# Gated feed-forward with per-sequence LoRA, then FP8-grid quantised linear layers

A Trainium2 kernel in raw Bass, and a series of changes to it. Each change is traced through the code, then its result is given.

The kernel processes 4096 tokens as eight tiles of 512, in two phases that run on five queues ordered only by semaphores. In the first phase each tile passes through eleven chunks of a gated feed-forward with gathered LoRA weights. The scalar engine makes high parts, the vector engine subtracts to get low parts, the tensor engine adds three products per term, and the result goes to `c0_dram`. The second phase rescales and rounds that result, applies three further linear layers with a second LoRA and a group-wise quantisation, and stores `out`. Most buffers have one or two copies, so a semaphore count must show that the last reader of a copy has finished before it is rewritten.

## The inputs

The reference program's inputs, by name, type and shape:

~~~text
x: float32 [128, 32, 512]
itok_B_2_6: int32 [128]
itok_B_0_23: int32 [128]
L0_cond_W_gate: float32 [1376, 512]
L0_cond_W_up: float32 [1376, 512]
L0_cond_W_down: float32 [512, 1376]
L0_cond_A_gate: float32 [1, 16, 16, 512]
L0_cond_B_gate: float32 [1, 16, 1376, 16]
L0_cond_A_up: float32 [1, 16, 16, 512]
L0_cond_B_up: float32 [1, 16, 1376, 16]
L0_cond_A_down: float32 [1, 16, 16, 1376]
L0_cond_B_down: float32 [1, 16, 512, 16]
L0_ffn_W: float32 [512, 512]
L0_ffn_b: float32 [512]
L1_cond_W: float32 [512, 512]
L1_cond_b: float32 [512]
L1_cond_lora_As: float32 [32, 512, 16]
L1_cond_lora_Bs: float32 [32, 16, 512]
L1_ffn_W: float32 [512, 512]
L1_ffn_bias: float32 [512]
~~~

## The kernel

This version passes the check below. Parts that the changes do not touch are left out, as marked.

~~~python
from contextlib import ExitStack
import numpy as np
import concourse.bass as bass
from concourse import mybir
P = 128
BATCH, SEQ, H = 128, 32, 512
N = BATCH * SEQ
KC = H // P
F = 1376
FC = -(-F // P)
TOK = 512
TILES = N // TOK
RANK = 16
GB = P // RANK
GTOK = GB * SEQ
GROUPS = TOK // GTOK
TB = TOK // SEQ
R0, R1 = 16, 32
GU = 2 * KC * P
WCOL = GU + H
BCOL = 2 * P
HCOL = GU + GROUPS * BCOL
QG = 32
NQ = H // QG
E4M3_MAX = 448.0
SUBNORMAL = 2.0 ** -6
ROUND4 = 1.5 * 2.0 ** 20
EXP_BITS = 0x7F800000
# ... lines 29 to 31 left out
I32 = mybir.dt.int32
U32 = mybir.dt.uint32
ACT = mybir.ActivationFunctionType
ALU = mybir.AluOpType
AX = mybir.AxisListType.X
def need(engine, semaphore, value):
    if isinstance(value, int) and value <= 0:
        return
    engine.wait_ge(semaphore, value)
def need_first(engine, semaphore, value, passed):
    if isinstance(value, int) and value <= 0:
        return
    engine.wait_ge(semaphore, value)
    engine.sem_inc(passed, 1)
def build(nc, xT, idx0, idx1, rep0, rep1, rankcol, masks, ident, Wc, Bgu, Agu, Ad, Bd, W0, b0, W1, b1,
          A1, B1, Wq, bq, out):
    c0_dram = nc.dram_tensor("c0_dram", (TILES, P, KC * TOK), F32).ap()
    ctx = ExitStack()
    phase_a, phase_b = ExitStack(), ExitStack()
    def sem(name):
        return ctx.enter_context(nc.semaphore(name))
    def sbuf(scope, name, shape, dtype=F32):
        return scope.enter_context(nc.sbuf_tensor(name, shape, dtype))
    with ctx:
        bank = [ctx.enter_context(nc.psum_tensor(f"bank{i}", [P, 512], F32)) for i in range(8)]
# ... lines 57 to 117 left out
        gv = [sbuf(phase_b, f"gv{i}", [P, NQ, QG]) for i in range(2)]
        gm = [sbuf(phase_b, f"gm{i}", [P, NQ, QG]) for i in range(2)]
        xq = [sbuf(phase_b, f"xq{i}", [P, H]) for i in range(4)]
        xqT_hi = sbuf(phase_b, "xqT_hi", [P, KC, TOK], F32R)
        xqT_lo = sbuf(phase_b, "xqT_lo", [P, KC, TOK], F32R)
        out_sb = sbuf(phase_b, "out_sb", [P, KC, TOK])
        wsc = sbuf(phase_b, "wsc", [P, KC, NQ])
        winv = sbuf(phase_b, "winv", [P, KC, NQ])
        phase_b.close()
        s_pool_passed, s_sp_passed = sem("s_pool_passed"), sem("s_sp_passed")
        s_const = sem("s_const")
        s_rows = sem("s_rows")
        s_now = sem("s_now")
        s_win = [sem(f"s_win{f}") for f in range(FC)]
        s_xin = sem("s_xin")
        s_agin = sem("s_agin")
        s_adin = sem("s_adin")
        s_bin = [sem(f"s_bin{i}") for i in range(2)]
        s_bdin = sem("s_bdin")
        s_xh, s_xl = sem("s_xh"), sem("s_xl")
        s_agh, s_agl = sem("s_agh"), sem("s_agl")
        s_hh, s_hl = sem("s_hh"), sem("s_hl")
        s_dh, s_dl = sem("s_dh"), sem("s_dl")
        s_bdh, s_bdl = sem("s_bdh"), sem("s_bdl")
        s_tm = sem("s_tm")
        s_th, s_tl = sem("s_th"), sem("s_tl")
        s_silu = sem("s_silu")
        s_act = sem("s_act")
        s_ah, s_al = sem("s_ah"), sem("s_al")
        s_c0 = sem("s_c0")
        s_cout = sem("s_cout")
# ... lines 149 to 160 left out
        s_cin, s_xbin, s_a1in, s_b1in = sem("s_cin"), sem("s_xbin"), sem("s_a1in"), sem("s_b1in")
        s_now1 = sem("s_now1")
        s_a1h, s_a1l, s_b1h, s_b1l = sem("s_a1h"), sem("s_a1l"), sem("s_b1h"), sem("s_b1l")
        s_qv, s_qe, s_qm, s_qs, s_q0 = sem("s_qv"), sem("s_qe"), sem("s_qm"), sem("s_qs"), sem("s_q0")
        s_f0, s_f0t, s_x1, s_x1h, s_x1l = sem("s_f0"), sem("s_f0t"), sem("s_x1"), sem("s_x1h"), sem("s_x1l")
        s_t1, s_t1m, s_t1h, s_t1l = sem("s_t1"), sem("s_t1m"), sem("s_t1h"), sem("s_t1l")
        s_c1, s_cev, s_cam, s_cgs, s_cgi = sem("s_c1"), sem("s_cev"), sem("s_cam"), sem("s_cgs"), sem("s_cgi")
        s_cv, s_ce, s_cm, s_cs, s_cq, s_xq = (sem("s_cv"), sem("s_ce"), sem("s_cm"), sem("s_cs"), sem("s_cq"),
                                              sem("s_xq"))
        s_tr, s_trh, s_trl = sem("s_tr"), sem("s_trh"), sem("s_trl")
# ... lines 171 to 174 left out
        def f32(ap):
            return ap.bitcast(F32)
        def bin_count(t, f):
            per = (FC + 1) // 2 if f % 2 == 0 else FC // 2
            return t * (32 * per) + 32 * (f // 2 + 1)
        block = ctx.enter_context(nc.Block())
        @block.sync
        def _(sp):
            def load_weights(f):
                sp.dma_start(w_raw[:, f, :], Wc[f]).then_inc(s_win[f], 16)
            def load_tile(t):
                need(sp, s_xl, t * KC)
                sp.dma_start(x_raw[:], xT[:, :, bass.ds(t * TOK, TOK)].rearrange("k p n -> p k n")).then_inc(s_xin, 16)
            def load_a(t, dst, src, semaphore, adapters):
                with sp.Fori(0, TB) as j:
                    r = sp.value_load(idx0_sb[0:1, bass.ds(t * TB + j, 1)] if adapters == R0 else
                                      idx1_sb[0:1, bass.ds(t * TB + j, 1)], min_val=0, max_val=adapters - 1)
                    sp.dma_start(dst[:, bass.ds(j, 1)], src[bass.ds(r, 1)].rearrange("o p c -> p o c"))\
                      .then_inc(semaphore, 16)
            def tile_a(t, first):
                load_tile(t)
                need_first(sp, s_agl, t * KC, s_sp_passed)
                load_a(t, ag_raw[:].rearrange("p j a k r -> p j (a k r)"), Agu, s_agin, R0)
                if first:
                    for f in range(FC):
                        load_weights(f)
                need_first(sp, s_dl, t * FC, s_sp_passed)
                load_a(t, ad_raw[:].rearrange("p j f r -> p j (f r)"), Ad, s_adin, R0)
                if not first:
                    store_c0(t - 1)
            def store_c0(t):
                sp.wait_ge(s_c0, t + 1)
                sp.dma_start(c0_dram[bass.ds(t, 1)].rearrange("o p c -> p o c"),
                             c0_sb[:].rearrange("p k (o n) -> p o (k n)", o=1)).then_inc(s_cout, 16)
            sp.dma_start(idx0_sb[:], idx0).then_inc(s_const, 16)
            sp.dma_start(idx1_sb[:], idx1).then_inc(s_const, 16)
            sp.dma_start(rep_sb[:, 0, :], rep0).then_inc(s_const, 16)
            sp.dma_start(rep_sb[:, 1, :], rep1).then_inc(s_const, 16)
            sp.dma_start(rank_sb[:], rankcol).then_inc(s_const, 16)
            sp.dma_start(mask_sb[:], masks).then_inc(s_const, 16)
            sp.dma_start(bias0[:], b0).then_inc(s_const, 16)
            sp.dma_start(biasq[:], bq).then_inc(s_const, 16)
            sp.wait_ge(s_const, 8 * 16)
            tile_a(0, True)
            with sp.Fori(1, TILES) as t:
                tile_a(t, False)
            store_c0(TILES - 1)
# ... lines 222 to 229 left out
            def load_b(t):
                if isinstance(t, int) and t == 0:
                    sp.wait_ge(s_preph, 2)
                need(sp, s_qv, t)
                sp.dma_start(c_raw[:].rearrange("p k (o n) -> p o (k n)", o=1),
                             c0_dram[bass.ds(t, 1)].rearrange("o p c -> p o c")).then_inc(s_cin, 16)
                if isinstance(t, int) and t == 0:
                    sp.wait_ge(s_prep, 9)
                need(sp, s_x1, t * KC)
                sp.dma_start(xb_raw[:], xT[:, :, bass.ds(t * TOK, TOK)].rearrange("k p n -> p k n")).then_inc(s_xbin, 16)
                need_first(sp, s_a1l, t, s_sp_passed)
                load_a(t, a1_raw[:].rearrange("p j k r -> p j (k r)"), A1, s_a1in, R1)
            def store_out(t):
                for m in range(KC):
                    sp.wait_ge(s_oe, t * KC + m + 1)
                    sp.dma_start(out[m, :, bass.ds(t * TOK, TOK)], out_sb[:, m, :]).then_inc(s_store, 16)
            load_b(0)
            load_b(1)
            with sp.Fori(0, TILES - 2) as t:
                load_b(t + 2)
                store_out(t)
            store_out(TILES - 2)
            store_out(TILES - 1)
            sp.wait_ge(s_store, TILES * KC * 16)
        @block.gpsimd
        def _(pool):
            def gather(dst, src, column, semaphore, element_offset=0):
                pool.indirect_dma_start(dst, None, src, bass.IndirectOffsetOnAxis(ap=row_now[:, column:column + 1], axis=0),
                                        element_offset=element_offset).then_inc(semaphore, 16)
            def tile_a(t):
                need(pool, s_bin[0], t * (32 * ((FC + 1) // 2)))
                need(pool, s_bin[1], t * (32 * (FC // 2)))
                need(pool, s_bdin, t * 32)
                nc.gpsimd.tensor_copy(row_now[:], row_sb[:, 0, bass.ds(t * GROUPS, GROUPS)]).then_inc(s_now, 1)
                need_first(pool, s_now, t + 1, s_pool_passed)
                for f in range(FC):
                    need_first(pool, s_hl, t * FC + (f - 1 if f >= 2 else -f), s_pool_passed)
                    for g in range(GROUPS):
                        gather(b_raw[f % 2][:, g * BCOL:(g + 1) * BCOL], Bgu, g, s_bin[f % 2], f * R0 * RANK * BCOL)
                    if f == 2:
                        need_first(pool, s_bdl, t, s_pool_passed)
                        for g in range(GROUPS):
                            gather(bd_raw[:, g, :], Bd, g, s_bdin)
            pool.wait_ge(s_rows, 1)
            tile_a(0)
            with pool.Fori(1, TILES) as t:
                tile_a(t)
            pool.wait_ge(s_stat, 2)
            nc.gpsimd.partition_all_reduce(stat[:, 2:4], stat[:, 0:2], P, bass.bass_isa.ReduceOp.max).then_inc(s_red, 1)
            pool.wait_ge(s_prep, 4)
            nc.gpsimd.tensor_tensor(w0_q[:], qv[:], qm[:], ALU.subtract).then_inc(s_prepq, 1)
            pool.wait_ge(s_prep, 12)
            nc.gpsimd.tensor_tensor(qv[:], qv[:], qm[:], ALU.subtract).then_inc(s_prepq, 1)
            pool.wait_ge(s_prepq, 2)
            nc.gpsimd.tensor_tensor(qv[:].rearrange("p k (g e) -> p (k g) e", e=QG),
                                    qv[:].rearrange("p k (g e) -> p (k g) e", e=QG),
                                    wsc[:].rearrange("p k g -> p (k g)").unsqueeze(2).broadcast_to([P, KC * NQ, QG]),
                                    ALU.mult).then_inc(s_prepq, 1)
            def gather_b1(t):
                need(pool, s_b1in, t * 32)
                need(pool, s_b1l, t)
                nc.gpsimd.tensor_copy(row_now[:], row_sb[:, 1, bass.ds(t * GROUPS, GROUPS)]).then_inc(s_now1, 1)
                need_first(pool, s_now1, t + 1, s_pool_passed)
                for g in range(GROUPS):
                    gather(b1_raw[:, g, :], B1, g, s_b1in)
            def quantise0(t):
                pool.wait_ge(s_qs, t + 1)
                need(pool, s_f0, t * KC)
                nc.gpsimd.tensor_tensor(q0[:], qv[:], qm[:], ALU.subtract).then_inc(s_q0, 1)
            def x1_low(t, par):
                for m in range(KC):
                    pool.wait_ge(s_x1h, t * KC + m + 1)
                    nc.gpsimd.tensor_tensor(x1_lo[:, m, :], x1[par][:, m, :], f32(x1_hi[:, m, :]), ALU.subtract)\
                      .then_inc(s_x1l, 1)
            def group_quantise(t, b):
                pool.wait_ge(s_cs, t * 4 + b + 1)
                nc.gpsimd.tensor_tensor(gv[b % 2][:], gv[b % 2][:], gm[b % 2][:], ALU.subtract).then_inc(s_cq, 1)
                pool.wait_ge(s_cq, t * 4 + b + 1)
                need(pool, s_tr, t * 4)
                nc.gpsimd.tensor_tensor(xq[b][:].rearrange("p (g e) -> p g e", e=QG), gv[b % 2][:],
                                        gscale[b % 2][:].unsqueeze(2).broadcast_to([P, NQ, QG]), ALU.mult).then_inc(s_xq, 1)
            def tile_b(t, par, more):
                if more:
                    gather_b1(t + 1)
                    quantise0(t + 1)
                for b in range(3):
                    group_quantise(t, b)
                if more:
                    x1_low(t + 1, 1 - par)
                group_quantise(t, 3)
            gather_b1(0)
            pool.wait_ge(s_wt, KC)
            quantise0(0)
            x1_low(0, 0)
            with pool.Fori(0, TILES // 2 - 1) as u:
                tile_b(2 * u, 0, True)
                tile_b(2 * u + 1, 1, True)
            tile_b(TILES - 2, 0, True)
            tile_b(TILES - 1, 1, False)
        @block.scalar
        def _(act):
            def hi(out_ap, in_ap):
                return nc.scalar.activation(out_ap, in_ap, ACT.Identity)
            def split_a(t):
                act.wait_ge(s_agin, t * (TB * 16) + TB * 16)
                need(act, s_u, t * FC - 1)
                need(act, s_dn, t * FC - 1)
                for k in range(KC):
                    for a in range(2):
                        ins = hi(h_hi[1][:, k * 512 + a * 256:k * 512 + a * 256 + 256].rearrange("p (j r) -> p j r", j=TB),
                                 ag_raw[:, :, a, k, :])
                    ins.then_inc(s_agh, 1)
            def split_x(t):
                act.wait_ge(s_xin, t * 16 + 16)
                need(act, s_u, t * FC)
                for k in range(KC):
                    hi(x_hi[:, k, :], x_raw[:, k, :]).then_inc(s_xh, 1)
            def split_gate_up(t, f):
                act.wait_ge(s_win[f], 16)
                act.wait_ge(s_bin[f % 2], bin_count(t, f))
                if f == 1:
                    act.wait_ge(s_ta, t * 2 + 2)
                else:
                    need(act, s_u, t * FC + (f - 1 if f else 0))
                hi(h_hi[f % 2][:, g_sec], w_raw[:, f, g_sec])
                hi(h_hi[f % 2][:, b_sec], b_raw[f % 2][:]).then_inc(s_hh, 1)
            def split_down(t, f):
                if f == 0:
                    act.wait_ge(s_adin, t * (TB * 16) + TB * 16)
                need(act, s_dn, t * FC + (f - 1 if f >= 2 else -f))
                hi(h_hi[f % 2][:, d_sec], w_raw[:, f, GU:WCOL])
                hi(ad_hi[f % 2][:], ad_raw[:, :, f, :]).then_inc(s_dh, 1)
            def split_t(t, i):
                act.wait_ge(s_tm, t * 3 + i + 1)
                need(act, (s_g, s_u, s_y)[i], (t * FC, t * FC, t)[i])
                hi(t_hi[:, i, :], tokm[:, i % 2, :]).then_inc(s_th, 1)
            def evacuate_c0(t):
                act.wait_ge(s_y, t + 1)
                need(act, s_cout, t * 16)
                need(act, s_amax, t)
                for m in range(KC):
                    ins = nc.scalar.activation(c0_sb[:, m, :], bank[m][:], ACT.Identity)
                ins.then_inc(s_c0, 1)
            def tile_a(t, first):
                split_a(t)
                split_x(t)
                split_gate_up(t, 0)
                split_t(t, 0)
                split_t(t, 1)
                for f in range(FC):
                    if f + 1 < FC:
                        split_gate_up(t, f + 1)
                    act.wait_ge(s_g, t * FC + f + 1)
                    need(act, s_act, t * FC + f)
                    nc.scalar.activation(silu_sb[:], bank[5 + (2 + 2 * f) % 3][:], ACT.Silu).then_inc(s_silu, 1)
                    if f == 0 and not first:
                        evacuate_c0(t - 1)
                    split_down(t, f)
                    if f == 5:
                        act.wait_ge(s_bdin, t * 32 + 32)
                        need(act, s_y, t)
                        hi(bd_hi[:], bd_raw[:]).then_inc(s_bdh, 1)
                    act.wait_ge(s_act, t * FC + f + 1)
                    need(act, s_dn, t * FC + (f - 1 if f >= 2 else -f))
                    hi(act_hi[f % 2][:], act_sb[:]).then_inc(s_ah, 1)
                split_t(t, 2)
            act.wait_ge(s_const, 8 * 16)
            tile_a(0, True)
            with act.Fori(1, TILES) as t:
# ... lines 399 to 407 left out
            def scale_c0(t):
                act.wait_ge(s_cin, t * 16 + 16)
                need(act, s_q0, t)
                nc.scalar.activation(qv[:], c_raw[:], ACT.Identity, scale=stat[:, 6:7]).then_inc(s_qv, 1)
            def split_a1(t):
                act.wait_ge(s_a1in, t * (TB * 16) + TB * 16)
                need(act, s_t1, t)
                hi(a1_hi[:], a1_raw[:].rearrange("p j k r -> p k j r")).then_inc(s_a1h, 1)
            def split_b1(t):
                act.wait_ge(s_b1in, t * 32 + 32)
                need(act, s_c1, t * 4)
                hi(b1_hi[:], b1_raw[:]).then_inc(s_b1h, 1)
            def ffn0(t, m):
                act.wait_ge(s_f0, t * KC + m + 1)
                need(act, s_x1, t * KC + m - 1)
                nc.scalar.activation(f0_sb[m % 2][:], bank[4 + m % 2][:], ACT.Identity, bias=bias0[:, m:m + 1],
                                     scale=stat[:, 8:9]).then_inc(s_f0t, 1)
            def x1_high(t, m, par):
                act.wait_ge(s_x1, t * KC + m + 1)
                need(act, s_c1, t * 4)
                hi(x1_hi[:, m, :], x1[par][:, m, :]).then_inc(s_x1h, 1)
            def first_half(t, par):
                ffn0(t, 0)
                ffn0(t, 1)
                x1_high(t, 0, par)
                ffn0(t, 2)
                x1_high(t, 1, par)
                ffn0(t, 3)
                x1_high(t, 2, par)
                x1_high(t, 3, par)
            def split_t1(t):
                act.wait_ge(s_t1m, t + 1)
                hi(t1_hi[:], tokm[:, 0, :]).then_inc(s_t1h, 1)
            def transposed(t, b):
                act.wait_ge(s_tr, t * 4 + b + 1)
                hi(xqT_hi[:, :, b * P:(b + 1) * P], bank[b][:].rearrange("p (k n) -> p k n", k=KC)).then_inc(s_trh, 1)
            def tile_b(t, par, more):
                if more:
                    scale_c0(t + 1)
                    split_a1(t + 1)
                    first_half(t + 1, 1 - par)
                for b in range(3):
                    transposed(t, b)
                if more:
                    split_t1(t + 1)
                    split_b1(t + 1)
                transposed(t, 3)
            split_a1(0)
            act.wait_ge(s_wt, KC)
            act.wait_ge(s_prepq, 3)
            scale_c0(0)
            first_half(0, 0)
            split_t1(0)
            split_b1(0)
            with act.Fori(0, TILES // 2 - 1) as u:
                tile_b(2 * u, 0, True)
                tile_b(2 * u + 1, 1, True)
            tile_b(TILES - 2, 0, True)
            tile_b(TILES - 1, 1, False)
        @block.vector
        def _(dve):
            def lo(out_ap, in_ap, hi_ap):
                return nc.vector.tensor_tensor(out_ap, in_ap, f32(hi_ap), ALU.subtract)
            dve.wait_ge(s_const, 8 * 16)
            nc.vector.tensor_scalar(row_sb[:], rep_sb[:], float(RANK), rank_sb[:, 0:1], ALU.mult, ALU.add).then_inc(s_rows, 1)
            def split_a(t):
                for k in range(KC):
                    dve.wait_ge(s_agh, t * KC + k + 1)
                    for a in range(2):
                        sec = slice(k * 512 + a * 256, k * 512 + a * 256 + 256)
                        ins = lo(h_lo[1][:, sec].rearrange("p (j r) -> p j r", j=TB), ag_raw[:, :, a, k, :],
                                 h_hi[1][:, sec].rearrange("p (j r) -> p j r", j=TB))
                    ins.then_inc(s_agl, 1)
            def split_x(t):
                for k in range(KC):
                    dve.wait_ge(s_xh, t * KC + k + 1)
                    lo(x_lo[:, k, :], x_raw[:, k, :], x_hi[:, k, :]).then_inc(s_xl, 1)
            def split_gate_up(t, f):
                dve.wait_ge(s_hh, t * FC + f + 1)
                lo(h_lo[f % 2][:, g_sec], w_raw[:, f, g_sec], h_hi[f % 2][:, g_sec])
                lo(h_lo[f % 2][:, b_sec], b_raw[f % 2][:], h_hi[f % 2][:, b_sec]).then_inc(s_hl, 1)
            def split_down(t, f):
                dve.wait_ge(s_dh, t * FC + f + 1)
                lo(h_lo[f % 2][:, d_sec], w_raw[:, f, GU:WCOL], h_hi[f % 2][:, d_sec])
                lo(ad_lo[f % 2][:], ad_raw[:, :, f, :], ad_hi[f % 2][:]).then_inc(s_dl, 1)
            def mask_t(t, i):
                if i < 2:
                    dve.wait_ge(s_ta, t * 2 + i + 1)
                else:
                    dve.wait_ge(s_td, t + 1)
                need(dve, s_tl, t * 3 + (i - 1 if i == 2 else -i))
                nc.vector.tensor_tensor(tokm[:, i % 2, :], (bank[5], bank[6], bank[4])[i][:], mask_sb[:, 0, :], ALU.mult)\
                  .then_inc(s_tm, 1)
            def split_t(t, i):
                dve.wait_ge(s_th, t * 3 + i + 1)
                lo(t_lo[:, i, :], tokm[:, i % 2, :], t_hi[:, i, :]).then_inc(s_tl, 1)
            def magnitude(t):
                dve.wait_ge(s_c0, t + 1)
                nc.vector.tensor_reduce(amax_sb[:, bass.ds(t, 1)], c0_sb[:].rearrange("p k n -> p (k n)"), AX, ALU.max,
                                        apply_absolute_value=True).then_inc(s_amax, 1)
            def tile_a(t, first):
                split_a(t)
                split_x(t)
                split_gate_up(t, 0)
                mask_t(t, 0)
                mask_t(t, 1)
                split_t(t, 0)
                split_t(t, 1)
                for f in range(FC):
                    if f + 1 < FC:
                        split_gate_up(t, f + 1)
                    if f == 0 and not first:
                        magnitude(t - 1)
                    split_down(t, f)
                    dve.wait_ge(s_silu, t * FC + f + 1)
                    dve.wait_ge(s_u, t * FC + f + 1)
                    need(dve, s_ah, t * FC + f)
                    need(dve, s_al, t * FC + f)
                    nc.vector.tensor_tensor(act_sb[:], silu_sb[:], bank[5 + (3 + 2 * f) % 3][:], ALU.mult).then_inc(s_act, 1)
                    if f == 5:
                        dve.wait_ge(s_bdh, t + 1)
                        lo(bd_lo[:], bd_raw[:], bd_hi[:]).then_inc(s_bdl, 1)
                    dve.wait_ge(s_ah, t * FC + f + 1)
                    lo(act_lo[f % 2][:], act_sb[:], act_hi[f % 2][:]).then_inc(s_al, 1)
                mask_t(t, 2)
                split_t(t, 2)
            tile_a(0, True)
            with dve.Fori(1, TILES) as t:
                tile_a(t, False)
            magnitude(TILES - 1)
# ... lines 538 to 540 left out
            nc.vector.tensor_reduce(stat[:, 1:2], c_raw[:].rearrange("p k n -> p (k n)"), AX, ALU.max,
                                    apply_absolute_value=True).then_inc(s_stat, 1)
            dve.wait_ge(s_red, 1)
            nc.vector.tensor_scalar(stat[:, 4:6], stat[:, 2:4], 1e-12, 1.0 / E4M3_MAX, ALU.max, ALU.mult).then_inc(s_stat, 1)
            dve.wait_ge(s_stat, 3)
            nc.vector.tensor_tensor(stat[:, 8:9], stat[:, 4:5], stat[:, 5:6], ALU.mult).then_inc(s_stat, 1)
            nc.vector.reciprocal(stat[:, 6:8], stat[:, 4:6]).then_inc(s_prep, 1)
            def magic(values, binades, semaphore, count, value_ready):
                dve.wait_ge(*value_ready)
                nc.vector.tensor_scalar(binades.bitcast(I32), values.bitcast(I32), EXP_BITS, None, ALU.bitwise_and)\
                  .then_inc(semaphore[0], 1)
                dve.wait_ge(semaphore[0], count[0])
                nc.vector.tensor_scalar(binades, binades, SUBNORMAL, ROUND4, ALU.max, ALU.mult).then_inc(semaphore[1], 1)
                dve.wait_ge(semaphore[1], count[1])
                nc.vector.tensor_tensor(values, values, binades, ALU.add).then_inc(semaphore[2], 1)
            magic(qv[:], qm[:], (s_prep,) * 3, (2, 3), (s_preph, 2))
            lo(w1_lo[:], out_sb[:], w1_hi[:]).then_inc(s_prep, 1)
            wq_groups = xb_raw[:].rearrange("p k (g e) -> p (k g) e", e=QG)
            nc.vector.tensor_reduce(wsc[:].rearrange("p k g -> p (k g)"), wq_groups, AX, ALU.max,
                                    apply_absolute_value=True).then_inc(s_prep, 1)
            dve.wait_ge(s_prep, 6)
            nc.vector.tensor_scalar(wsc[:], wsc[:], 1e-8, 1.0 / E4M3_MAX, ALU.max, ALU.mult).then_inc(s_prep, 1)
# ... lines 563 to 573 left out
            def quantise0(t):
                magic(qv[:], qm[:], (s_qe, s_qm, s_qs), (t + 1, t + 1), (s_qv, t + 1))
            def split_a1(t):
                dve.wait_ge(s_a1h, t + 1)
                lo(a1_lo[:], a1_raw[:].rearrange("p j k r -> p k j r"), a1_hi[:]).then_inc(s_a1l, 1)
            def split_b1(t):
                dve.wait_ge(s_b1h, t + 1)
                lo(b1_lo[:], b1_raw[:], b1_hi[:]).then_inc(s_b1l, 1)
            def residual0(t, par):
                dve.wait_ge(s_xbin, t * 16 + 16)
                need(dve, s_oe, t * KC - KC)
                for m in range(KC):
                    dve.wait_ge(s_f0t, t * KC + m + 1)
                    nc.vector.tensor_tensor(x1[par][:, m, :], f0_sb[m % 2][:], xb_raw[:, m, :], ALU.add).then_inc(s_x1, 1)
            def mask_t1(t):
                dve.wait_ge(s_t1, t + 1)
                need(dve, s_t1l, t)
                nc.vector.tensor_tensor(tokm[:, 0, :], bank[6][:], mask_sb[:, 1, :], ALU.mult).then_inc(s_t1m, 1)
            def split_t1(t):
                dve.wait_ge(s_t1h, t + 1)
                lo(t1_lo[:], tokm[:, 0, :], t1_hi[:]).then_inc(s_t1l, 1)
            def group_quantise(t, b):
                n = t * 4 + b
                v, m, gs = gv[b % 2], gm[b % 2], gscale[b % 2]
                dve.wait_ge(s_c1, n + 1)
                need(dve, s_cv, n)
                nc.vector.tensor_tensor(c1_sb[:].rearrange("p g e -> p (g e)"), bank[b][:], bias1[:], ALU.add)\
                  .then_inc(s_cev, 1)
                dve.wait_ge(s_cev, n + 1)
                need(dve, s_xq, n - 1 if b else n)
                nc.vector.tensor_reduce(gs[:], c1_sb[:], AX, ALU.max, apply_absolute_value=True).then_inc(s_cam, 1)
                dve.wait_ge(s_cam, n + 1)
                nc.vector.tensor_scalar(gs[:], gs[:], 1e-8, 1.0 / E4M3_MAX, ALU.max, ALU.mult).then_inc(s_cgs, 1)
                dve.wait_ge(s_cgs, n + 1)
                nc.vector.reciprocal(ginv[:], gs[:]).then_inc(s_cgi, 1)
                dve.wait_ge(s_cgi, n + 1)
                nc.vector.tensor_tensor(v[:], c1_sb[:], ginv[:].unsqueeze(2).broadcast_to([P, NQ, QG]), ALU.mult)\
                  .then_inc(s_cv, 1)
                magic(v[:], m[:], (s_ce, s_cm, s_cs), (n + 1, n + 1), (s_cv, n + 1))
            def transposed(t, b):
                dve.wait_ge(s_trh, t * 4 + b + 1)
                part = slice(b * P, (b + 1) * P)
                lo(xqT_lo[:, :, part], bank[b][:].rearrange("p (k n) -> p k n", k=KC), xqT_hi[:, :, part]).then_inc(s_trl, 1)
            def output(t, par):
                for m in range(KC):
                    dve.wait_ge(s_o, t * KC + m + 1)
                    need(dve, s_store, t * (KC * 16))
                    nc.vector.scalar_tensor_tensor(out_sb[:, m, :], bank[4 + m % 2][:], biasq[:, m:m + 1],
                                                   x1[par][:, m, :], ALU.add, ALU.add).then_inc(s_oe, 1)
            def tile_b(t, par, more):
                if more:
                    quantise0(t + 1)
                    split_a1(t + 1)
                for b in range(3):
                    group_quantise(t, b)
                if more:
                    residual0(t + 1, 1 - par)
                group_quantise(t, 3)
                for b in range(3):
                    transposed(t, b)
                if more:
                    mask_t1(t + 1)
                    split_t1(t + 1)
                    split_b1(t + 1)
                transposed(t, 3)
                output(t, par)
            split_a1(0)
            quantise0(0)
            residual0(0, 0)
            mask_t1(0)
            split_t1(0)
            split_b1(0)
            with dve.Fori(0, TILES // 2 - 1) as u:
                tile_b(2 * u, 0, True)
                tile_b(2 * u + 1, 1, True)
            tile_b(TILES - 2, 0, True)
            tile_b(TILES - 1, 1, False)
        @block.tensor
        def _(pe):
            def product(dst, s_hi, s_lo, m_hi, m_lo, first, last):
                nc.tensor.matmul(dst, s_hi, m_hi, start=first, stop=False, skip_group_check=True)
                nc.tensor.matmul(dst, s_hi, m_lo, start=False, stop=False, skip_group_check=True)
                return nc.tensor.matmul(dst, s_lo, m_hi, start=False, stop=last, skip_group_check=True)
            def toks(g):
                return slice(g * GTOK, (g + 1) * GTOK)
            def lora_a(t):
                pe.wait_ge(s_agl, t * KC + KC)
                for i in range(2):
                    if i == 0:
                        need(pe, s_act, t * FC - 1)
                    else:
                        need(pe, s_silu, t * FC)
                    for k in range(KC):
                        if i == 0:
                            pe.wait_ge(s_xl, t * KC + k + 1)
                        for g in range(GROUPS):
                            at = k * 512 + i * 256 + g * P
                            ins = product(bank[5 + i][:, toks(g)], h_hi[1][:, at:at + P], h_lo[1][:, at:at + P],
                                          x_hi[:, k, toks(g)], x_lo[:, k, toks(g)], k == 0 and g == 0, k == KC - 1)
                    ins.then_inc(s_ta, 1)
            def gate_up(t, f, i):
                dst = bank[5 + (2 + i + 2 * f) % 3]
                hh, hl = h_hi[f % 2], h_lo[f % 2]
                if i == 0:
                    pe.wait_ge(s_hl, t * FC + f + 1)
                    if f == 0:
                        need(pe, s_act, t * FC)
                    elif f == 1:
                        pe.wait_ge(s_tm, t * 3 + 2)
                    else:
                        pe.wait_ge(s_act, t * FC + f - 1)
                elif f == 0:
                    pe.wait_ge(s_tm, t * 3 + 1)
                else:
                    pe.wait_ge(s_silu, t * FC + f)
                for k in range(KC):
                    w = slice((i * KC + k) * P, (i * KC + k + 1) * P)
                    product(dst[:], hh[:, w], hl[:, w], x_hi[:, k, :], x_lo[:, k, :], k == 0, False)
                if f == 0:
                    pe.wait_ge(s_tl, t * 3 + i + 1)
                for g in range(GROUPS):
                    w = slice(GU + g * BCOL + i * P, GU + g * BCOL + (i + 1) * P)
# ... lines 696 to 698 left out
            def down(t, f):
                hh, hl, ah, al = h_hi[f % 2], h_lo[f % 2], act_hi[f % 2], act_lo[f % 2]
                pe.wait_ge(s_dl, t * FC + f + 1)
                pe.wait_ge(s_al, t * FC + f + 1)
                if f == 0:
                    need(pe, s_tm, t * 3)
# ... lines 705 to 716 left out
            def lora_down(t):
                pe.wait_ge(s_bdl, t + 1)
                pe.wait_ge(s_tl, t * 3 + 3)
                for m in range(KC):
                    for g in range(GROUPS):
                        w = slice(m * P, (m + 1) * P)
                        ins = product(bank[m][:, toks(g)], bd_hi[:, g, w], bd_lo[:, g, w], t_hi[:, 2, toks(g)],
                                      t_lo[:, 2, toks(g)], False, g == GROUPS - 1)
                ins.then_inc(s_y, 1)
            def tile_a(t):
                lora_a(t)
                for f in range(FC):
                    gate_up(t, f, 0)
                    gate_up(t, f, 1)
                    if f:
                        down(t, f - 1)
                down(t, FC - 1)
                lora_down(t)
# ... lines 735 to 743 left out
            def ffn0(t):
                pe.wait_ge(s_q0, t + 1)
                need(pe, s_oe, t * KC - KC)
                for m in range(KC):
                    if m >= 2:
                        pe.wait_ge(s_f0t, t * KC + m - 1)
                    for k in range(KC):
                        ins = nc.tensor.matmul(bank[4 + m % 2][:], w0_q[:, k, m * P:(m + 1) * P], q0[:, k, :],
                                               start=k == 0, stop=k == KC - 1)
                    ins.then_inc(s_f0, 1)
            def lora1_a(t):
                pe.wait_ge(s_a1l, t + 1)
                need(pe, s_t1m, t)
                for k in range(KC):
                    pe.wait_ge(s_x1l, t * KC + k + 1)
                    for g in range(GROUPS):
                        adapters = slice(g * GB, (g + 1) * GB)
                        ins = product(bank[6][:, toks(g)], a1_hi[:, k, adapters, :].rearrange("p j r -> p (j r)"),
                                      a1_lo[:, k, adapters, :].rearrange("p j r -> p (j r)"), x1_hi[:, k, toks(g)],
                                      x1_lo[:, k, toks(g)], k == 0 and g == 0, k == KC - 1)
                ins.then_inc(s_t1, 1)
            def cond1(t, b):
# ... lines 766 to 768 left out
                if b == 0:
                    pe.wait_ge(s_t1l, t + 1)
                    pe.wait_ge(s_b1l, t + 1)
                product(bank[b][:], t1_hi[:, part], t1_lo[:, part], b1_hi[:, b * P // GTOK, :], b1_lo[:, b * P // GTOK, :],
                        False, True).then_inc(s_c1, 1)
            def transpose(t, b):
                pe.wait_ge(s_xq, t * 4 + b + 1)
                for k in range(KC):
                    ins = nc.tensor.transpose(bank[b][:, k * P:(k + 1) * P], xq[b][:, k * P:(k + 1) * P], ident_sb[:])
                ins.then_inc(s_tr, 1)
            def ffn1(t):
                pe.wait_ge(s_trl, t * 4 + 4)
                for m in range(KC):
                    if m < 2:
                        pe.wait_ge(s_f0t, t_next(t) * KC)
                    else:
                        pe.wait_ge(s_oe, t * KC + m - 1)
                    for k in range(KC):
# ... lines 787 to 790 left out
            def t_next(t):
                return min(t + 2, TILES) if isinstance(t, int) else t + 2
            def tile_b(t, more):
                for b in range(4):
                    cond1(t, b)
                if more:
                    ffn0(t + 1)
                for b in range(3):
                    transpose(t, b)
                if more:
                    lora1_a(t + 1)
                transpose(t, 3)
                ffn1(t)
            pe.wait_ge(s_wtl, KC)
            ffn0(0)
            lora1_a(0)
            with pe.Fori(0, TILES - 1) as t:
                tile_b(t, True)
            tile_b(TILES - 1, False)
def kernel(x, itok_B_2_6, itok_B_0_23, L0_cond_W_gate, L0_cond_W_up, L0_cond_W_down, L0_cond_A_gate, L0_cond_B_gate,
           L0_cond_A_up, L0_cond_B_up, L0_cond_A_down, L0_cond_B_down, L0_ffn_W, L0_ffn_b, L1_cond_W, L1_cond_b,
           L1_cond_lora_As, L1_cond_lora_Bs, L1_ffn_W, L1_ffn_bias):
    import concourse.bacc as bacc
    from concourse.bass_utils import run_bass_kernel_spmd
    pad = FC * P - F
    def tall(w):
        return np.pad(np.asarray(w), [(0, pad)] + [(0, 0)] * (np.ndim(w) - 1))
    def feature_major(w):
        return np.asarray(w).T.reshape(KC, P, -1).transpose(1, 0, 2)
    gate, up = (tall(w).reshape(FC, P, KC, P).transpose(0, 3, 2, 1) for w in (L0_cond_W_gate, L0_cond_W_up))
    down = tall(np.asarray(L0_cond_W_down).T).reshape(FC, P, H)
    chunks = np.concatenate([gate.reshape(FC, P, KC * P), up.reshape(FC, P, KC * P), down], axis=2)
    b_gu = np.stack([np.pad(np.asarray(b)[0], [(0, 0), (0, pad), (0, 0)]).reshape(R0, FC, P, RANK).transpose(1, 0, 3, 2)
                     for b in (L0_cond_B_gate, L0_cond_B_up)], axis=3)
    a_gu = np.stack([np.asarray(a)[0].reshape(R0, RANK, KC, P).transpose(0, 3, 2, 1)
                     for a in (L0_cond_A_gate, L0_cond_A_up)], axis=2)
    a_d = np.pad(np.asarray(L0_cond_A_down)[0], [(0, 0), (0, 0), (0, pad)]).reshape(R0, RANK, FC, P).transpose(0, 3, 2, 1)
    b_d = np.asarray(L0_cond_B_down)[0].transpose(0, 2, 1)
    a_1 = np.asarray(L1_cond_lora_As).reshape(R1, KC, P, RANK).transpose(0, 2, 1, 3)
    block = (np.arange(P)[:, None] // RANK == np.arange(TOK)[None, :] // SEQ % GB).astype(np.float32)
    def rows(idx):
        return np.repeat(np.asarray(idx).reshape(-1, GB).T, RANK, axis=0)
    arrays = {
        "xT": np.asarray(x).reshape(N, H).T.reshape(KC, P, N),
        "idx0": np.asarray(itok_B_2_6).reshape(1, BATCH),
        "idx1": np.asarray(itok_B_0_23).reshape(1, BATCH),
        "rep0": rows(itok_B_2_6),
        "rep1": rows(itok_B_0_23),
        "rankcol": (np.arange(P) % RANK).astype(np.float32).reshape(P, 1),
        "masks": np.stack([0.5 * block, 2.0 * block], axis=1).astype(np.float32),
        "ident": np.eye(P, dtype=np.float32),
        "Wc": chunks,
        "Bgu": b_gu.reshape(FC * R0 * RANK, BCOL),
        "Agu": a_gu.reshape(R0, P, 2 * KC * RANK),
        "Ad": a_d.reshape(R0, P, FC * RANK),
        "Bd": b_d.reshape(R0 * RANK, H),
        "W0": feature_major(L0_ffn_W),
        "b0": np.asarray(L0_ffn_b).reshape(KC, P).T,
        "W1": feature_major(L1_cond_W),
        "b1": np.broadcast_to(np.asarray(L1_cond_b), (P, H)),
        "A1": a_1.reshape(R1, P, KC * RANK),
        "B1": np.asarray(L1_cond_lora_Bs).reshape(R1 * RANK, H),
        "Wq": np.asarray(L1_ffn_W).reshape(KC, P, H).transpose(1, 0, 2),
        "bq": np.asarray(L1_ffn_bias).reshape(KC, P).T,
    }
    nc = bacc.Bacc("TRN2", target_bir_lowering=False, num_devices=1)
    inputs, args = {}, []
    for name, a in arrays.items():
        a = np.ascontiguousarray(a)
        inputs[name] = a
        args.append(nc.dram_tensor(name, a.shape, mybir.dt.from_np(a.dtype), kind="ExternalInput").ap())
    out = nc.dram_tensor("out", (KC, P, N), F32, kind="ExternalOutput").ap()
    build(nc, *args, out)
    result = run_bass_kernel_spmd(nc, [inputs], core_ids=[0]).results[0]["out"]
    return np.ascontiguousarray(np.asarray(result).reshape(H, N).T).reshape(BATCH, SEQ, H)
~~~

## The check

Each version is built for the chip and then run in the instruction-level simulator with its race detector on. The run must end, and the outputs must be finite and agree with the reference within bounds. A version can fail by a data race (a PSUM bank conflict among them), a semaphore race, a deadlock, NaN or inf, wrong values, a read of memory that it has not written, or a refusal by the build. The simulator fills memory that was never written with NaN and refuses most reads of bytes that still belong to an earlier tile.

## Change 1, to the kernel above

~~~diff
--- before.py
+++ after.py
@@ -38,11 +38,6 @@
     if isinstance(value, int) and value <= 0:
         return
     engine.wait_ge(semaphore, value)
-def need_first(engine, semaphore, value, passed):
-    if isinstance(value, int) and value <= 0:
-        return
-    engine.wait_ge(semaphore, value)
-    engine.sem_inc(passed, 1)
 def build(nc, xT, idx0, idx1, rep0, rep1, rankcol, masks, ident, Wc, Bgu, Agu, Ad, Bd, W0, b0, W1, b1,
           A1, B1, Wq, bq, out):
     c0_dram = nc.dram_tensor("c0_dram", (TILES, P, KC * TOK), F32).ap()
@@ -124,7 +119,6 @@
         wsc = sbuf(phase_b, "wsc", [P, KC, NQ])
         winv = sbuf(phase_b, "winv", [P, KC, NQ])
         phase_b.close()
-        s_pool_passed, s_sp_passed = sem("s_pool_passed"), sem("s_sp_passed")
         s_const = sem("s_const")
         s_rows = sem("s_rows")
         s_now = sem("s_now")
@@ -186,6 +180,7 @@
                 need(sp, s_xl, t * KC)
                 sp.dma_start(x_raw[:], xT[:, :, bass.ds(t * TOK, TOK)].rearrange("k p n -> p k n")).then_inc(s_xin, 16)
             def load_a(t, dst, src, semaphore, adapters):
+                sp.wait_ge(s_const, 8 * 16)
                 with sp.Fori(0, TB) as j:
                     r = sp.value_load(idx0_sb[0:1, bass.ds(t * TB + j, 1)] if adapters == R0 else
                                       idx1_sb[0:1, bass.ds(t * TB + j, 1)], min_val=0, max_val=adapters - 1)
@@ -193,12 +188,12 @@
                       .then_inc(semaphore, 16)
             def tile_a(t, first):
                 load_tile(t)
-                need_first(sp, s_agl, t * KC, s_sp_passed)
+                need(sp, s_agl, t * KC)
                 load_a(t, ag_raw[:].rearrange("p j a k r -> p j (a k r)"), Agu, s_agin, R0)
                 if first:
                     for f in range(FC):
                         load_weights(f)
-                need_first(sp, s_dl, t * FC, s_sp_passed)
+                need(sp, s_dl, t * FC)
                 load_a(t, ad_raw[:].rearrange("p j f r -> p j (f r)"), Ad, s_adin, R0)
                 if not first:
                     store_c0(t - 1)
@@ -237,7 +232,7 @@
                     sp.wait_ge(s_prep, 9)
                 need(sp, s_x1, t * KC)
                 sp.dma_start(xb_raw[:], xT[:, :, bass.ds(t * TOK, TOK)].rearrange("k p n -> p k n")).then_inc(s_xbin, 16)
-                need_first(sp, s_a1l, t, s_sp_passed)
+                need(sp, s_a1l, t)
                 load_a(t, a1_raw[:].rearrange("p j k r -> p j (k r)"), A1, s_a1in, R1)
             def store_out(t):
                 for m in range(KC):
@@ -254,6 +249,7 @@
         @block.gpsimd
         def _(pool):
             def gather(dst, src, column, semaphore, element_offset=0):
+                pool.wait_ge(s_rows, 1)
                 pool.indirect_dma_start(dst, None, src, bass.IndirectOffsetOnAxis(ap=row_now[:, column:column + 1], axis=0),
                                         element_offset=element_offset).then_inc(semaphore, 16)
             def tile_a(t):
@@ -261,13 +257,13 @@
                 need(pool, s_bin[1], t * (32 * (FC // 2)))
                 need(pool, s_bdin, t * 32)
                 nc.gpsimd.tensor_copy(row_now[:], row_sb[:, 0, bass.ds(t * GROUPS, GROUPS)]).then_inc(s_now, 1)
-                need_first(pool, s_now, t + 1, s_pool_passed)
+                pool.wait_ge(s_now, t + 1)
                 for f in range(FC):
-                    need_first(pool, s_hl, t * FC + (f - 1 if f >= 2 else -f), s_pool_passed)
+                    need(pool, s_hl, t * FC + (f - 1 if f >= 2 else -f))
                     for g in range(GROUPS):
                         gather(b_raw[f % 2][:, g * BCOL:(g + 1) * BCOL], Bgu, g, s_bin[f % 2], f * R0 * RANK * BCOL)
                     if f == 2:
-                        need_first(pool, s_bdl, t, s_pool_passed)
+                        need(pool, s_bdl, t)
                         for g in range(GROUPS):
                             gather(bd_raw[:, g, :], Bd, g, s_bdin)
             pool.wait_ge(s_rows, 1)
@@ -289,7 +285,7 @@
                 need(pool, s_b1in, t * 32)
                 need(pool, s_b1l, t)
                 nc.gpsimd.tensor_copy(row_now[:], row_sb[:, 1, bass.ds(t * GROUPS, GROUPS)]).then_inc(s_now1, 1)
-                need_first(pool, s_now1, t + 1, s_pool_passed)
+                pool.wait_ge(s_now1, t + 1)
                 for g in range(GROUPS):
                     gather(b1_raw[:, g, :], B1, g, s_b1in)
             def quantise0(t):
@@ -495,7 +491,7 @@
                     dve.wait_ge(s_ta, t * 2 + i + 1)
                 else:
                     dve.wait_ge(s_td, t + 1)
-                need(dve, s_tl, t * 3 + (i - 1 if i == 2 else -i))
+                need(dve, s_th, t * 3 + (i - 1 if i == 2 else -1 if i == 1 else 0))
                 nc.vector.tensor_tensor(tokm[:, i % 2, :], (bank[5], bank[6], bank[4])[i][:], mask_sb[:, 0, :], ALU.mult)\
                   .then_inc(s_tm, 1)
             def split_t(t, i):
~~~

The change drops `need_first` with its two `passed` semaphores in favour of plain waits, adds a wait on `s_const` in `load_a` and on `s_rows` in `gather`, and makes `mask_t` wait on `s_th` instead of `s_tl`. Two things are to be checked: whether every gather into `b_raw` stays ordered after its `s_hl` wait, and whether `mask_t` overwrites `tokm` only after `split_t` has read it.

`gather` for chunk `f` writes `b_raw[f % 2]`. The scalar copy of that half raises `s_hh`; the vector subtraction waits on `s_hh`, reads the half and raises `s_hl`. With `FC` = 11, `t * FC + (f - 1 if f >= 2 else -f)` is the count of the half's last user: chunk `f - 2`, or chunk 10 or 9 of the preceding tile. `need` puts that wait on the gpsimd queue ahead of both gathers, and the Trainium skill's DMA page says waits happen on the issuing sequencer before dispatch. No printed line waits on a `passed` semaphore.

`mask_t` now waits for `s_th` at 3t, 3t − 1 or 3t + 1, so the scalar read is over. The vector read raises `s_tl`. `lora_down(t)` waits for `s_tl` at 3t + 3, ahead of `lora_a(t + 1)`, whose `s_ta` increments gate the next tile's first two masks. Inside a tile, `gate_up(t, 0, 0)` waits for `s_tl` at 3t + 1, and the vector engine's `s_u` wait for the bank filled after it precedes `mask_t(t, 2)`. Both reads come first.

Verdict: it passes the check.

Result: the version passed the check.

## Change 2, on top of change 1

~~~diff
--- before.py
+++ after.py
@@ -180,7 +180,6 @@
                 need(sp, s_xl, t * KC)
                 sp.dma_start(x_raw[:], xT[:, :, bass.ds(t * TOK, TOK)].rearrange("k p n -> p k n")).then_inc(s_xin, 16)
             def load_a(t, dst, src, semaphore, adapters):
-                sp.wait_ge(s_const, 8 * 16)
                 with sp.Fori(0, TB) as j:
                     r = sp.value_load(idx0_sb[0:1, bass.ds(t * TB + j, 1)] if adapters == R0 else
                                       idx1_sb[0:1, bass.ds(t * TB + j, 1)], min_val=0, max_val=adapters - 1)
@@ -249,7 +248,6 @@
         @block.gpsimd
         def _(pool):
             def gather(dst, src, column, semaphore, element_offset=0):
-                pool.wait_ge(s_rows, 1)
                 pool.indirect_dma_start(dst, None, src, bass.IndirectOffsetOnAxis(ap=row_now[:, column:column + 1], axis=0),
                                         element_offset=element_offset).then_inc(semaphore, 16)
             def tile_a(t):
@@ -491,7 +489,7 @@
                     dve.wait_ge(s_ta, t * 2 + i + 1)
                 else:
                     dve.wait_ge(s_td, t + 1)
-                need(dve, s_th, t * 3 + (i - 1 if i == 2 else -1 if i == 1 else 0))
+                need(dve, s_tl, t * 3 + (i - 1 if i == 2 else -i))
                 nc.vector.tensor_tensor(tokm[:, i % 2, :], (bank[5], bank[6], bank[4])[i][:], mask_sb[:, 0, :], ALU.mult)\
                   .then_inc(s_tm, 1)
             def split_t(t, i):
@@ -583,7 +581,6 @@
                     nc.vector.tensor_tensor(x1[par][:, m, :], f0_sb[m % 2][:], xb_raw[:, m, :], ALU.add).then_inc(s_x1, 1)
             def mask_t1(t):
                 dve.wait_ge(s_t1, t + 1)
-                need(dve, s_t1l, t)
                 nc.vector.tensor_tensor(tokm[:, 0, :], bank[6][:], mask_sb[:, 1, :], ALU.mult).then_inc(s_t1m, 1)
             def split_t1(t):
                 dve.wait_ge(s_t1h, t + 1)
@@ -592,7 +589,6 @@
                 n = t * 4 + b
                 v, m, gs = gv[b % 2], gm[b % 2], gscale[b % 2]
                 dve.wait_ge(s_c1, n + 1)
-                need(dve, s_cv, n)
                 nc.vector.tensor_tensor(c1_sb[:].rearrange("p g e -> p (g e)"), bank[b][:], bias1[:], ALU.add)\
                   .then_inc(s_cev, 1)
                 dve.wait_ge(s_cev, n + 1)
~~~

The change removes the `s_const` wait from `load_a`, the `s_rows` wait from `gather`, and the `s_t1l` and `s_cv` waits from `mask_t1` and `group_quantise`, and returns `mask_t` to `s_tl`. Two things are to be checked: whether `tokm` and `c1_sb` are rewritten only after their earlier readers finish, and whether every gather in a group follows the waits on `s_now` and `s_hl`.

`mask_t1(t)` writes `tokm[:, 0, :]`. The previous tile's scalar read raises `s_t1h`, and the vector read waits on that and raises `s_t1l` to t. On the tensor queue `cond1(t - 1, 0)` waits for `s_t1l` at t, and `lora1_a(t)` stands later in the same `tile_b(t - 1)`. It raises `s_t1` to t + 1, which `mask_t1(t)` still awaits, so both reads are over. For `c1_sb`, with n = `t * 4 + b`, the last reader is the product of call n − 1, which raises `s_cv` to n. `magic` in that call already executed `dve.wait_ge(*value_ready)` for `s_cv` at n. `mask_t` waits for `s_tl` at the count of each half's last reader.

On gpsimd, `pool.wait_ge(s_now, t + 1)` follows the `row_now` copy, and `need(pool, s_hl, ...)` precedes the `GROUPS` = 2 gathers of a chunk. By the Trainium skill's DMA page the sequencer waits before dispatch, so the second gather issues behind the same waits. `s_rows` and `s_const` are awaited once before tile 0.

Verdict: it passes the check.

Result: the version passed the check.

## Change 3, to the kernel above

~~~diff
--- before.py
+++ after.py
@@ -321,7 +321,9 @@
             pool.wait_ge(s_wt, KC)
             quantise0(0)
             x1_low(0, 0)
-            with pool.Fori(0, TILES // 2 - 1) as u:
+            tile_b(0, 0, True)
+            tile_b(1, 1, True)
+            with pool.Fori(1, TILES // 2 - 1) as u:
                 tile_b(2 * u, 0, True)
                 tile_b(2 * u + 1, 1, True)
             tile_b(TILES - 2, 0, True)
@@ -459,7 +461,9 @@
             first_half(0, 0)
             split_t1(0)
             split_b1(0)
-            with act.Fori(0, TILES // 2 - 1) as u:
+            tile_b(0, 0, True)
+            tile_b(1, 1, True)
+            with act.Fori(1, TILES // 2 - 1) as u:
                 tile_b(2 * u, 0, True)
                 tile_b(2 * u + 1, 1, True)
             tile_b(TILES - 2, 0, True)
@@ -643,7 +647,9 @@
             mask_t1(0)
             split_t1(0)
             split_b1(0)
-            with dve.Fori(0, TILES // 2 - 1) as u:
+            tile_b(0, 0, True)
+            tile_b(1, 1, True)
+            with dve.Fori(1, TILES // 2 - 1) as u:
                 tile_b(2 * u, 0, True)
                 tile_b(2 * u + 1, 1, True)
             tile_b(TILES - 2, 0, True)
@@ -804,7 +810,8 @@
             pe.wait_ge(s_wtl, KC)
             ffn0(0)
             lora1_a(0)
-            with pe.Fori(0, TILES - 1) as t:
+            tile_b(0, True)
+            with pe.Fori(1, TILES - 1) as t:
                 tile_b(t, True)
             tile_b(TILES - 1, False)
 def kernel(x, itok_B_2_6, itok_B_0_23, L0_cond_W_gate, L0_cond_W_up, L0_cond_W_down, L0_cond_A_gate, L0_cond_B_gate,
~~~

The change peels the first `tile_b` calls out of the second-phase loops, two on gpsimd, scalar and vector and one on tensor, and starts those loops at 1. Two things are to be checked: whether each engine still runs every tile once, in order, with the matching `par`, and whether the peeled calls, with integer `t` in `need` and `t_next`, keep every wait their buffers require.

`TILES` is 8. On gpsimd, scalar and vector the order is `tile_b(0, 0, True)`, `tile_b(1, 1, True)`, then u = 1 and 2 for tiles 2 to 5, then 6 and 7. The tensor queue runs 0, then 1 to 6 from `pe.Fori(1, TILES - 1)`, then 7. Each engine runs eight tiles once in order, and `par` is t modulo 2 throughout.

With an integer t, `need` drops only waits whose value is zero or less, which a semaphore counting up from zero meets at once. In tile 0 these include `s_tr` and `s_store` at 0, `s_cv` at 0 for b = 0, and `s_xq` at 0 for b = 0 and 1. No earlier tile has filled those buffers. At b = 2 the wait for `s_xq` at 1 remains, guarding the second use of `gscale[0]`; tile 1 keeps `s_tr` at 4 and `s_store` at 64. `t_next(0)` is min(2, 8) = 2, equal to `t + 2`. The resulting `s_f0t` count of 8 is reached, because `ffn0(1)` is issued before `ffn1(0)`.

Verdict: it passes the check.

Result: the version passed the check.

## Change 4, on top of change 2

~~~diff
--- before.py
+++ after.py
@@ -489,7 +489,7 @@
                     dve.wait_ge(s_ta, t * 2 + i + 1)
                 else:
                     dve.wait_ge(s_td, t + 1)
-                need(dve, s_tl, t * 3 + (i - 1 if i == 2 else -i))
+                need(dve, s_th, t * 3 + (i - 1 if i == 2 else -1 if i == 1 else 0))
                 nc.vector.tensor_tensor(tokm[:, i % 2, :], (bank[5], bank[6], bank[4])[i][:], mask_sb[:, 0, :], ALU.mult)\
                   .then_inc(s_tm, 1)
             def split_t(t, i):
@@ -516,7 +516,6 @@
                     dve.wait_ge(s_silu, t * FC + f + 1)
                     dve.wait_ge(s_u, t * FC + f + 1)
                     need(dve, s_ah, t * FC + f)
-                    need(dve, s_al, t * FC + f)
                     nc.vector.tensor_tensor(act_sb[:], silu_sb[:], bank[5 + (3 + 2 * f) % 3][:], ALU.mult).then_inc(s_act, 1)
                     if f == 5:
                         dve.wait_ge(s_bdh, t + 1)
~~~

The change makes `mask_t` wait on `s_th` instead of `s_tl`, and removes the `s_al` wait before the vector engine writes `act_sb`. Two things are to be checked: whether the subtraction into `act_lo` has finished reading `act_sb` before the next product overwrites it, and whether both the scalar and the vector reads of `tokm` in `split_t` precede the next `mask_t` write to that half.

The vector product writes `act_sb` and raises `s_act`. The scalar copy into `act_hi` reads it and raises `s_ah`; the subtraction into `act_lo` waits for that `s_ah` count, reads `act_sb` and raises `s_al`. In tile 0 the product for f = 1 waits for `s_silu` at 2, `s_u` at 2 and `s_ah` at 1. `s_ah` is 1 before the f = 0 subtraction may start, and `s_silu` at 2 rests on `s_act` at 1. On the tensor queue `gate_up(0, 1, 1)` precedes `down(0, 0)`, where `s_al` at 1 is awaited, so `s_u` does not carry that read either. The overwrite of `act_sb` is unordered against it.

On the chip the Vector queue is strict FIFO, as the Trainium skill's PSUM page states, and four subtractions stand between, but no semaphore shows that the read has finished, and the race detector requires one.

For `tokm`, `s_th` covers the scalar read. The tensor queue's `s_tl` waits, at 3t + 3 before the next `s_ta` and at 3t + 1 in `gate_up(t, 0, 0)`, cover the vector read. The race is on `act_sb` alone.

Verdict: it fails with a data race.

Result: the version failed with a data race.

~~~text
RaceCondition: Single-core race (core 0)
WRITE(act_sb) without proper synchronization with prior op READ(act_sb) which is DVE instruction #25, but this WRITE is only synchronized with DVE instructions through #24.
Prior Instruction I-1632 : DVE TensorTensor wait:S[s_ah]>=1 out=[dt.float32r@act_lo0_set:[[512, 128], [1, 512]]] in=[dt.float32@act_sb_set:[[512, 128], [1, 512]], dt.float32@act_hi0_set:[[512, 128], [1, 512]]] op=AluOpType.subtract  update:S[s_al]++1
Current Instruction I-1642 : DVE TensorTensor wait:S[s_ah]>=1 out=[dt.float32@act_sb_set:[[512, 128], [1, 512]]] in=[dt.float32@silu_sb_set:[[512, 128], [1, 512]], dt.float32@bank7_set:[[512, 128], [1, 512]]] op=AluOpType.mult  update:S[s_act]++1
~~~
